# A change to a kernel

A Trainium2 kernel in raw Bass. Each change is traced through the code before it is run; then its result is given, and at the end why.

## The inputs

From the reference program:

~~~python
kernel_name = 'mk_flamingo_gated_d1_seqx_r2_4d1db9'
~~~

The reference program's inputs, by name, type and shape:

~~~text
x: float32 [8, 512, 512]
ctx_1024: float32 [8, 512, 512]
g_xattn: float32 [1]
g_ffn: float32 [1]
L0_xattn_Wq: float32 [512, 512]
L0_xattn_bq: float32 [512]
L0_xattn_Wk: float32 [512, 512]
L0_xattn_bk: float32 [512]
L0_xattn_Wv: float32 [512, 512]
L0_xattn_bv: float32 [512]
L0_xattn_Wo: float32 [512, 512]
L0_xattn_bo: float32 [512]
L0_ffn_Wr: float32 [512, 8]
L0_ffn_br: float32 [8]
L0_ffn_W1: float32 [8, 512, 2048]
L0_ffn_b1: float32 [8, 2048]
L0_ffn_W2: float32 [8, 2048, 512]
L0_ffn_b2: float32 [8, 512]
~~~

## The kernel

This version passes the check below. Parts that the changes do not touch are left out, as marked.

~~~python
import math
from contextlib import ExitStack
import concourse.bass as bass
from concourse import mybir
B, S, D = 8, 512, 512
H, HD = 16, 32
E, F = 8, 2048
N = B * S
CAP = math.ceil(1.2 * N / E)
P = 128
KT = D // P
NT = N // P
NG = H // 4
MT = F // P
C = -(-CAP // P)
CHUNK_ORDER = (C - 1,) + tuple(range(C - 1))
EPS = 1e-5
SX = 16.0
SW = 256.0
SQ = 16.0
SA = 64.0
f32, f16, bf16, i32 = mybir.dt.float32, mybir.dt.float16, mybir.dt.bfloat16, mybir.dt.int32
ALU = mybir.AluOpType
ACT = mybir.ActivationFunctionType
AX = mybir.AxisListType
VP = 5
# ... lines 27 to 34 stand in the diff
UNITS = 4 * NG
LAG_B, LAG_C = 6, 7
SLOTS = UNITS + LAG_C
LN_SLOT = 1
QK_FIRST, QK_SLOT = 4, (0, 1, 3, 4)
V_FIRST, V_SLOT = 2, (5, 6)
X2T_SLOT, PARTS_SLOT, LG_SLOT = 2, 4, 5
STORE_GROUP = 1
GROUP_END = [LAG_C + 4 * g + 3 for g in range(NG)]
PAIRS, PT_UNITS = 4, 5
SUMS = {10: (("pair", 0),), 12: (("pair", 1),), 14: (("pair", 2),), 16: (("pair", 3),), 17: (("unit", 8),),
        18: (("unit", 9), ("unit", 10)), 19: (("unit", 11),), 20: (("unit", 12), ("unit", 13)),
        21: (("unit", 14),), 22: (("unit", 15),)}
SUM_ORDER = [term for slot in sorted(SUMS) for term in SUMS[slot]]
SUM_COUNT = len(SUM_ORDER)
GROUP_SUMS = [[i for i, (kind, n) in enumerate(SUM_ORDER) if n // (2 if kind == "pair" else 4) == g] for g in range(NG)]
SUMS_END = [max(slot for slot in SUMS for term in SUMS[slot] if SUM_ORDER.index(term) in GROUP_SUMS[g]) for g in range(NG)]
GROUP_NORM = [16, 18, 20, 23]
GROUP_SPLIT = [17, 19, 21, 23]
X_NORM_SLOT = (5, 5, 6, 6)
def chunk_rows(c):
    return min(P, CAP - c * P)
def later_qk(s):
    return [QK_FIRST + j for j, slot in enumerate(QK_SLOT) if slot == s]
def sum_of_unit(u):
    return SUM_ORDER.index(("pair", u // 2) if u < 2 * PAIRS else ("unit", u))
def later_v(s):
    return [V_FIRST + j for j, slot in enumerate(V_SLOT) if slot == s]
# ... lines 63 to 65 left out
        self.before, self.per, self.at = [0] * 8, [0] * 8, {}
# ... lines 67 to 70 left out
        before, per, at = self.before, self.per, self.at
        self.before = [b + rounds * p for b, p in zip(before, per)]
# ... lines 73 to 77 left out
def layer_kernel(nc, x, ctx_in, g_x, g_f, Wq, bq, Wk, bk, Wv, bv, Wo, bo, Wr, br, W1, b1, W2, b2, out):
# ... lines 79 to 86 left out
    with stack:
        def sem(name):
            return stack.enter_context(nc.semaphore(name))
        def holder(es):
            return lambda name, shape, dt: es.enter_context(nc.sbuf_tensor(name, shape, dt))
        keep = holder(stack)
        ident = keep("ident", [P, P], f32)
# ... lines 94 to 102 left out
        psum = stack.enter_context(nc.psum_tensor("psum", [P, 8, 512], f32))
# ... lines 104 to 146 left out
        w1 = sb("w1", [P, 2, KT, F], f16)
        w2 = sb("w2", [P, 2, MT, D], f16)
        stage = sb("stage", [P, 2, F], f32)
        xg = sb("xg", [P, C, 2 * D], f16)
        xgT = sb("xgT", [P, 2 * KT, C * P], f16)
# ... lines 152 to 156 left out
        b1c = sb("b1c", [P, E, MT], f32)
        ident16 = sb("ident16", [P, P], f16)
        hot = sb("hot", [P, NT, P], bf16)
        iota_p = sb("iota_p", [P, P], bf16)
        slot_p = sb("slot_p", [P, E, NT], f32)
        c_of = sb("c_of", [P, E, NT], f32)
        parts = sb("parts", [P, E, NT, VP], bf16)
        c_row = sb("c_row", [P, C], f32)
        p_e = sb("p_e", [P, NT], f32)
        mask_e = sb("mask_e", [P, NT, C], bf16)
        val_e = sb("val_e", [P, NT, VW], bf16)
# ... lines 168 to 178 left out
        r = {n: free_rows[:, i * NT * E:(i + 1) * NT * E] for i, n in enumerate(names)}
        rs = {n: free_rows[:, len(names) * NT * E + i * NT:len(names) * NT * E + (i + 1) * NT]
              for i, n in enumerate("m1 z rz s1 m2 s2".split())}
        tile_no = sr("tile_no", [P, NT], f32)
        row_no = sr("row_no", [P, NT], f32)
# ... lines 184 to 199 left out
        hT = sb("hT", [P, 2, MT, CAP], f16)
# ... lines 201 to 251 left out
        def use(key, b):
            return use_last(key) if isinstance(b, int) and b == B - 1 else use_loop(key, b)
        def use_before(key, b):
            return use_last(key) if isinstance(b, int) and b == B else use_loop(key, b, back=1)
        bank_full = [sem(f"bank_full{i}") for i in range(8)]
        bank_read = [sem(f"bank_read{i}") for i in range(8)]
        def claim(pe, where, key, b=0):
            bank, n = where(key, b)
            if not (isinstance(n, int) and n == 0):
                pe.wait_ge(bank_read[bank], n)
            return psum[:, bank, :], bank_full[bank]
        def filled(eng, where, key, b=0):
            bank, n = where(key, b)
            eng.wait_ge(bank_full[bank], n + 1)
            return psum[:, bank, :], bank_read[bank]
        def read_by_last(where, key, b=0):
            bank, _ = where(key, b)
            return psum[:, bank, :], bank_read[bank]
# ... lines 270 to 300 left out
        r_in, r_consts, r_step, r_tanh, r_exp = (sem(n) for n in ("r_in", "r_consts", "r_step", "r_tanh", "r_exp"))
        bits_ready, masks_ready = sem("bits_ready"), sem("masks_ready")
        gT_full, cnt_ready, cnt_summed, next_ready, round_step = (
            sem(n) for n in ("gT_full", "cnt_ready", "cnt_summed", "next_ready", "round_step"))
# ... lines 305 to 309 left out
        chunk_hi = sem("chunk_hi")
        chunk_split = sem("chunk_split")
# ... lines 312 to 314 left out
        xg_in, xgT_full, xgT_read = sem("xg_in"), sem("xgT_full"), sem("xgT_read")
        xgT_in = sem("xgT_in")
        h_full, h_read, h_hi, h_ready = (sem(n) for n in ("h_full", "h_read", "h_hi", "h_ready"))
        y_full, b2_in, y_biased, y_ready, y_added = (sem(n) for n in ("y_full", "b2_in", "y_biased", "y_ready", "y_added"))
        block = stack.enter_context(nc.Block())
        PARTS = ((0, 0), (0, 1), (1, 0))
        ROWS = (("hi", "lo", "hi"), ("hi", "hi", "lo"))
        CHUNKS = ((0, 308), (308, CAP))
        def settle(eng):
            eng.sem_inc(settled, 1)
        def stack_heads(eng, b, i):
            which, m = QK_ORDER[i]
            n = "qk".index(which)
# ... lines 328 to 330 left out
            for rows, part in enumerate(ROWS[n]):
                src = qk_rows[n, m, ("hi", "lo").index(part)].rearrange("(j d) s -> d j s", j=4)
# ... lines 333 to 345 left out
        def bank16_rows(k):
            return psum[:, k, :].bitcast(f16).rearrange("p (i q) -> p i q", q=P)
        @block.sync
        def _(sp):
# ... lines 350 to 355 left out
            for n, v in enumerate((bq, bk, bv)):
# ... lines 357 to 384 left out
            def batch(b, first, last):
                if not last:
                    if first:
# ... lines 388 to 395 left out
                for g in range(NG):
                    sp.wait_ge(mrow_ready, NG * b + g + 1)
                    rows = stk[96:98, 0, 4 * g:4 * g + 4, :].rearrange("o h (t a q) -> o (h t) a q", t=KT, a=4)
                    for a in range(4):
                        sp.dma_start(rows[:, :, a, :], mrow[32 * a:32 * a + 32, g, :]).then_inc(mrow_in[g], 16)
                    if g == 0:
                        for i in range(QK_FIRST + 2, NQ):
                            stack_heads(sp, b, i)
                    if not last and g == NG - 1:
                        inputs_turned(b, 0)
                        inputs_turned(b, 1)
                    if g == STORE_GROUP:
                        if not first:
                            store_rows(b)
                            sp.wait_ge(x1_stored, 16 * KT * b)
                            sp.wait_ge(x2n_ready, KT * b)
                        settle(sp)
                        sp.dma_start(xres[:, :, :], x_b[b]).then_inc(xres_in, 16)
            batch(0, True, False)
            with sp.Fori(1, B - 1) as b:
                batch(b, False, False)
            batch(B - 1, False, True)
            store_rows(B)
            attention_over(sp)
            stores_over(sp)
# ... lines 421 to 427 stand in the diff
                for i in two:
                    chunk(8 * e + i, i, W1[e, i * P:(i + 1) * P, :], 1)
            def tokens_turned(n):
                sp.wait_ge(xg_in, 16 * C * n)
                settle(sp)
                sp.wait_ge(h_full, 2 * MT * n)
                settle(sp)
                for c in range(C):
                    sp.dma_start(xgT[:, :, c * P:(c + 1) * P], xg[:, c, :], transpose=True).then_inc(xgT_in, 16)
            for i in range(4):
                if i >= 2:
                    sp.wait_ge(chunk_in[i % 2], 16)
                sp.dma_start(first_stage(i), W1[0, i * P:(i + 1) * P, :]).then_inc(chunk_in[i % 2], 16)
            def expert(e, last):
                if isinstance(e, int) and e == 0:
                    for c in range(C):
                        sp.wait_ge(xg_first[c], 16)
                for i in range(4):
                    chunk(8 * e + 4 + i, i, W2[e, i * 4 * P:(i + 1) * 4 * P, :], 4)
                    if i == 1:
                        sp.wait_ge(y_biased, C * e)
                        sp.dma_start(b2b[:, :], b2[bass.ds(e, 1), :].to_broadcast((P, D))).then_inc(b2_in, 16)
                if not last:
                    w1_chunks(e + 1, (0, 1))
                    tokens_turned(e + 1)
# ... lines 453 to 458 left out
        def _(pool):
            g = nc.gpsimd
            g.memset(ident[:, :], 0.0).then_inc(ident_zero, 1)
# ... lines 462 to 465 left out
            g.affine_select(out=ident[:, :], in_=ident[:, :], compare_op=ALU.not_equal, fill=1.0, base=0,
# ... lines 467 to 482 left out
            g.tensor_copy(same_e[:, :].rearrange("p (t e) -> p t e", e=E),
                          expert_of[:, :].rearrange("p (o e) -> p o e", o=1).to_broadcast((P, NT // 2, E))).then_inc(masks_ready, 1)
            pool.wait_ge(masks_ready, 1)
            g.affine_select(out=rows_above[:, :].rearrange("p (t e) -> p t e", e=E),
                            in_=same_e[:, :].rearrange("p (t e) -> p t e", e=E), compare_op=ALU.is_gt, fill=0.0, base=0,
                            pattern=[[E, NT // 2], [0, E]], channel_multiplier=-1).then_inc(masks_ready, 1)
            def batch(b, first, last):
                heads_stacked(pool, b)
                for i, (which, m) in enumerate(QK_ORDER):
                    if i in (0, 2) and not first:
                        for tt in (i, i + 1):
                            inverse_deviation(1, tt, KT * b + (tt - KT))
                    n = "qk".index(which)
# ... lines 496 to 539 left out
            g.iota(tile_no[:, :], pattern=[[1, NT]], channel_multiplier=0, **iota).then_inc(r_consts, 1)
            g.iota(row_no[:, :], pattern=[[0, NT]], channel_multiplier=1, **iota).then_inc(r_consts, 1)
# ... lines 542 to 544 left out
            g.tensor_copy(ident16[:, :], ident[:, :]).then_inc(r_consts, 1)
            pool.wait_ge(r_consts, 9)
            for k, numbers in enumerate((tile_no, row_no)):
                g.tensor_copy(parts[:, :, :, k], numbers[:, :].rearrange("p (o t) -> p o t", o=1).to_broadcast(
                    (P, E, NT))).then_inc(r_consts, 1)
# ... lines 550 to 555 left out
            def gather(n):
                pool.wait_ge(tab_read, 2 * n + 2)
                if isinstance(n, int) and n == 1:
                    pool.wait_ge(xgT_full, C)
                elif not isinstance(n, int):
                    pool.wait_ge(xgT_in, 16 * C * n - 16 * C)
                settle(pool)
                for c in range(C):
                    landed = xg_first[c] if isinstance(n, int) and n == 0 else xg_in
# ... lines 565 to 568 left out
            def expert(e, last):
                if not last:
                    gather(e + 1)
                for i, c in enumerate(CHUNK_ORDER):
# ... lines 573 to 586 left out
        def _(act):
# ... lines 588 to 621 left out
            def batch(b, last):
                rows, parts, logits = router_copy(use, b, b)
                def queries_keys(i):
                    which, m = QK_ORDER[i]
                    n = "qk".index(which)
# ... lines 627 to 648 left out
                for t in range(SLOTS + 1):
# ... lines 650 to 661 left out
                    for hf in range(2):
                        if 0 <= u < UNITS:
# ... lines 664 to 670 left out
                            s.activation(pt_units[u % PT_UNITS][:, hf, :, :], psum[:, bank:bank + 2, :], ACT.Exp,
# ... lines 672 to 678 left out
                    if t in GROUP_END[:-1]:
                        gr = GROUP_END.index(t)
                        act.wait_ge(pv_done, UNITS * b + 4 * gr + 4)
                        act.wait_ge(norm_done, NG * b + max(gr - 1, 0))
                        s.activation(osum[:, gr % 2, 0, :], psum[:, 6, :], ACT.Copy).then_inc(osum_ready, 1)
                    if t in SUMS_END[:-1]:
                        gr = SUMS_END.index(t)
                        act.wait_ge(sums_done, SUM_COUNT * b + (GROUP_SUMS[gr][-1] + 1))
                        act.wait_ge(norm_done, NG * b + max(gr - 1, 0))
                        s.activation(osum[:, gr % 2, 1, :], psum[:, 7, :], ACT.Copy).then_inc(sums_ready, 1)
                    if last and t == GATING[0] + 1:
                        act.wait_ge(r_step, R_LOGITS)
                        s.activation(r["prob"][:, 0:T_LAST * E], r["d"][:, 0:T_LAST * E], ACT.Exp).then_inc(r_exp, 1)
                    if t in GROUP_SPLIT:
                        gr = GROUP_SPLIT.index(t)
# ... lines 694 to 703 left out
            for part, (t0, t1) in enumerate(LAST_PARTS):
# ... lines 705 to 711 left out
            act.wait_ge(r_step, R_GATES + R_LOGITS)
            s.activation(r["prob"][:, T_LAST * E:], r["d"][:, T_LAST * E:], ACT.Exp).then_inc(r_exp, 1)
            ps, read = filled(act, post, "b1")
            s.activation(b1c[:, :, :], ps[:, 0:P].rearrange("p (e m) -> p e m", e=E), ACT.Copy).then_inc(read, 1)
            def split_chunk(n, i, which):
                act.wait_ge(chunk_in[i % 2], 8 * n + 16 - 8 * (i % 2))
                dst = w1[:, 0, i, :] if which == 1 else w2[:, 0, 4 * i:4 * i + 4, :].rearrange("p k d -> p (k d)")
                s.activation(dst, stage[:, i % 2, :], ACT.Copy, scale=SW).then_inc(chunk_hi, 1)
            def first_hi(i):
                act.wait_ge(chunk_in[i % 2], 16 * (i // 2) + 16)
                s.activation(w1[:, 0, i, :], first_stage(i), ACT.Copy, scale=SW).then_inc(chunk_hi, 1)
            first_hi(0)
            first_hi(1)
            act.wait_ge(r_step, 2 * R_GATES)
            act.wait_ge(r_tanh, 1)
            gs = r["gs"][:, :].rearrange("p (t e) -> p e t", e=E)
            s.activation(r["gs"][:, :], r["g"][:, :], ACT.Copy, scale=tgf[:, 1:2]).then_inc(parts_ready, 1)
            for k in range(2, VP):
                if k == 2:
                    act.wait_ge(parts_ready, 1)
                else:
                    act.wait_ge(parts_left, k - 2)
                s.activation(parts[:, :, :, k], gs, ACT.Copy).then_inc(parts_ready, 1)
            first_hi(2)
            first_hi(3)
            copied(act, post, "b1")
            def expert(e, last):
# ... lines 739 to 751 stand in the diff
                    for i in range(4):
                        split_chunk(8 * e + 8 + i, i, 1)
            expert(0, False)
            with act.Fori(1, E - 1) as e:
                expert(e, False)
            expert(E - 1, True)
        @block.vector
        def _(dve):
            v = nc.vector
            v.memset(wr[:, :, :], 0.0).then_inc(wr_zero, 1)
            dve.wait_ge(consts_ready, 4)
            v.reduce_sum(pick[:, :], ident[:, :].rearrange("p (k e) -> p e k", e=32)[:, 0:E, :], AX.X).then_inc(pick_ready, 1)
            def norm_stats(which, tt, n, src):
                v.bn_stats(stats[:, which, tt, :], src).then_inc(ln_stats[which], 1)
                dve.wait_ge(ln_stats[which], n + 1)
                settle(dve)
                v.bn_aggr(mv[:, which, tt, :], stats[:, which, tt, :]).then_inc(ln_mv[which], 1)
            def normalise(which, tt, n, src, dst, done):
                dve.wait_ge(ln_rstd[which], n + 1)
                v.tensor_scalar(dst, src, mv[:, which, tt, 0:1], rstd[:, which, tt:tt + 1],
                                ALU.subtract, ALU.mult).then_inc(done, 1)
            v.reduce_sum(expert_of[:, :], ident[:, :].rearrange("p (t e) -> p e t", e=E), AX.X).then_inc(pick_ready, 1)
            dve.wait_ge(consts_ready, 6)
            for i in range(ROUNDS):
                v.tensor_scalar(bits[:, i, :], col_no[:, :], BITS - 2 - 2 * i, None, ALU.logical_shift_left).then_inc(bits_ready, 1)
# ... lines 777 to 808 left out
            def scaled_logits(t0, t1, n):
                ts = slice(t0, t1)
                logits = lg[:, 1:, :].rearrange("p b (t e) -> p (b t) e", e=E)
                v.scalar_tensor_tensor(d[:, ts, :], logits[:, ts, :], 1.0 / SX, each_tile(brb[:, :], t0, t1), ALU.mult, ALU.add).then_inc(r_step, 1)
                dve.wait_ge(r_step, n + 1)
                v.reduce_max(m1[:, ts], d[:, ts, :], AX.X).then_inc(r_step, 1)
                dve.wait_ge(r_step, n + 2)
                v.tensor_tensor(d[:, ts, :], d[:, ts, :], over_e(m1, t0, t1), ALU.subtract).then_inc(r_step, 1)
                dve.wait_ge(r_step, n + 3)
                v.scalar_tensor_tensor(score[:, ts, :], d[:, ts, :], 0.0, each_tile(first8[:, :], t0, t1), ALU.is_ge, ALU.mult).then_inc(r_step, 1)
            def first_choice(t0, t1, n):
                ts = slice(t0, t1)
                dve.wait_ge(r_step, n + 4)
                v.reduce_max(s1[:, ts], score[:, ts, :], AX.X).then_inc(r_step, 1)
                dve.wait_ge(r_step, n + 5)
                v.tensor_tensor(hot1[:, ts, :], score[:, ts, :], over_e(s1, t0, t1), ALU.is_equal).then_inc(r_step, 1)
                dve.wait_ge(r_exp, 1 if n == 0 else 2)
                v.reduce_sum(z[:, ts], prob[:, ts, :], AX.X).then_inc(r_step, 1)
                dve.wait_ge(r_step, n + 6)
                v.scalar_tensor_tensor(d[:, ts, :], hot1[:, ts, :], -FLOOR, d[:, ts, :], ALU.mult, ALU.add).then_inc(r_step, 1)
                dve.wait_ge(r_step, n + 7)
                v.reciprocal(rz[:, ts], z[:, ts]).then_inc(r_step, 1)
            def second_choice(t0, t1, n):
                ts = slice(t0, t1)
                dve.wait_ge(r_step, n + 8)
                v.reduce_max(m2[:, ts], d[:, ts, :], AX.X).then_inc(r_step, 1)
                dve.wait_ge(r_step, n + 9)
                v.tensor_tensor(prob[:, ts, :], prob[:, ts, :], over_e(rz, t0, t1), ALU.mult).then_inc(r_step, 1)
                dve.wait_ge(r_step, n + 10)
                v.tensor_tensor(d[:, ts, :], d[:, ts, :], over_e(m2, t0, t1), ALU.subtract).then_inc(r_step, 1)
                dve.wait_ge(r_step, n + 12)
                v.scalar_tensor_tensor(score[:, ts, :], d[:, ts, :], 0.0, each_tile(first8[:, :], t0, t1), ALU.is_ge, ALU.mult).then_inc(r_step, 1)
            def chosen_gates(t0, t1, n):
                ts = slice(t0, t1)
                dve.wait_ge(r_step, n + 13)
                v.reduce_max(s2[:, ts], score[:, ts, :], AX.X).then_inc(r_step, 1)
                dve.wait_ge(r_step, n + 14)
                v.tensor_tensor(hot2[:, ts, :], score[:, ts, :], over_e(s2, t0, t1), ALU.is_equal).then_inc(r_step, 1)
                dve.wait_ge(r_step, n + 15)
                v.tensor_tensor(hot1[:, ts, :], hot1[:, ts, :], hot2[:, ts, :], ALU.add).then_inc(r_step, 1)
                dve.wait_ge(r_step, n + R_GATES - 1)
                v.tensor_tensor(gate[:, ts, :], prob[:, ts, :], hot1[:, ts, :], ALU.mult).then_inc(r_step, 1)
            def batch(b, last):
# ... lines 852 to 856 left out
                def inverse_sums(g):
# ... lines 858 to 860 left out
                    else:
                        dve.wait_ge(sums_done, SUM_COUNT * b + SUM_COUNT)
                        dve.wait_ge(norm_done, NG * b + g)
                        sums = psum[:, 7, :]
                    v.transpose(turned_sums[:, :], sums).then_inc(sums_turned, 1)
                    dve.wait_ge(sums_turned, NG * b + g + 1)
                    own = mx[:, NT // 2 * g:NT // 2 * g + NT // 2]
# ... lines 868 to 870 left out
                    v.transpose(osum[:, g % 2, 1, :].rearrange("p (c k) -> p c k", k=32),
                                own.rearrange("p (c o) -> p c o", o=1).to_broadcast((P, NT // 2, 32))).then_inc(rinv_done, 1)
# ... lines 873 to 877 left out
                for t in range(SLOTS + 1):
# ... lines 879 to 909 left out
                    if t in GROUP_NORM:
                        g = GROUP_NORM.index(t)
# ... lines 912 to 916 left out
                        v.tensor_tensor(t32[:, :], osum[:, g % 2, 0, :] if g < NG - 1 else psum[:, 6, :], osum[:, g % 2, 1, :],
# ... lines 918 to 950 left out
            v.reduce_sum(group[:, :], ident[:, :].rearrange("p (j r) -> p r j", r=VW), AX.X).then_inc(select_ready, 1)
            scaled_logits(T_LAST, NT, R_GATES)
# ... lines 953 to 955 left out
            first_choice(T_LAST, NT, R_GATES)
            second_choice(T_LAST, NT, R_GATES)
            chosen_gates(T_LAST, NT, R_GATES)
            gates_T = psum[:, 2, 0:2 * P]
            dve.wait_ge(r_consts, R_CONSTS)
            dve.wait_ge(bits_ready, ROUNDS)
            dve.wait_ge(gT_full, 2)
            for i in range(ROUNDS):
# ... lines 964 to 977 left out
                v.scalar_tensor_tensor(chosen[:, :, 0:n], psum[:, 1, 0:4].rearrange("p (k o) -> p k o", o=1).to_broadcast((P, 4, n)),
# ... lines 979 to 983 left out
            for kind, compare in enumerate((ALU.is_gt, ALU.is_equal)):
                for half in range(2):
                    j = 2 * kind + half
                    with nc.allow_low_precision(reason="counts up to P, exact in bfloat16"):
                        v.tensor_scalar(marks[:, j, 1:P + 1], gates_T[:, half * P:(half + 1) * P], tau[:, :], None, compare,
                                        ALU.add, accum_out=totals[:, j:j + 1]).then_inc(marks_ready, 1)
            dve.wait_ge(rows_summed, 1)
            v.tensor_tensor(marks[:, :, 0:1], psum[:, 3, 0:4].rearrange("p (j o) -> p j o", o=1),
                            first_kept[:, :].rearrange("p (j o) -> p j o", o=1), ALU.add).then_inc(kept_step, 1)
            v.tensor_scalar(room[:, :], psum[:, 3, 4:5], -1.0, float(CAP), ALU.mult, ALU.add).then_inc(kept_step, 1)
# ... lines 994 to 1005 left out
            pos_e = by_expert(psum[:, 2, 0:NT * E])
# ... lines 1007 to 1013 left out
            def take_expert(n):
                dve.wait_ge(tab_summed, n)
                v.tensor_copy(p_e[:, :], slot_p[:, n, :]).then_inc(val_ready, 1)
                v.tensor_tensor(mask_e[:, :, :], c_of[:, n, :].rearrange("p (t o) -> p t o", o=1).to_broadcast((P, NT, C)),
                                c_row[:, :].rearrange("p (o c) -> p o c", o=1).to_broadcast((P, NT, C)),
                                ALU.is_equal).then_inc(val_ready, 1)
                dve.wait_ge(val_ready, 3 * n + 2)
                v.tensor_tensor(val_e[:, :, 0:VP * C].rearrange("p t (k c) -> p t k c", c=C),
                                mask_e[:, :, :].rearrange("p t (o c) -> p t o c", o=1).to_broadcast((P, NT, VP, C)),
                                parts[:, n, :, :].rearrange("p t (k o) -> p t k o", o=1).to_broadcast((P, NT, VP, C)),
                                ALU.mult).then_inc(val_ready, 1)
            def hot_rows(t):
                v.tensor_scalar(hot[:, t, :], iota_p[:, :], p_e[:, t:t + 1], None, ALU.is_equal).then_inc(hot_ready, 1)
            def copy_table(n):
                dve.wait_ge(tab_summed, n + 1)
                dve.wait_ge(tab_full, n)
                v.tensor_copy(by_tile[:, :], psum[:, 5, 0:P]).then_inc(tab_copied, 1)
            def read_table(n):
                dve.wait_ge(tab_full, n + 1)
                dve.wait_ge(idx_kept, 2 * n)
                if not (isinstance(n, int) and n < 2):
                    dve.wait_ge(xg_in, 16 * C * n - 16 * C)
                v.tensor_copy(idx_new[:, :], psum[:, 5, 256:256 + C]).then_inc(tab_read, 1)
                v.tensor_copy(gate_new[:, :], psum[:, 5, 256 + C:256 + 2 * C]).then_inc(tab_read, 1)
            def split_quarter(n, i, q, which):
                if q == 0:
                    dve.wait_ge(chunk_hi, n + 1)
                cols = slice(q * F // 4, (q + 1) * F // 4)
# ... lines 1042 to 1049 stand in the diff
            def copy_chunk(c):
                dve.wait_ge(xgT_full, c + 1)
                v.tensor_copy(xgT[:, :, c * P:(c + 1) * P], bank16_rows(6 + c % 2)).then_inc(xgT_read, 1)
            dve.wait_ge(parts_ready, VP - 1)
            take_expert(0)
            for t in range(NT):
                hot_rows(t)
# ... lines 1057 to 1091 stand in the diff
                    rows = chunk_rows(c)
                    if more >= 1 and i < 4:
                        for q in range(4):
                            split_quarter(8 * e + 8 + i, i, q, 1)
                    dve.wait_ge(y_full, C * e + i + 1)
                    dve.wait_ge(y_ready, C * e + i)
                    v.scalar_tensor_tensor(y32[0:rows, :], psum[0:rows, Y_BANK[i], :], 1.0 / SW, b2b[0:rows, :],
                                           ALU.mult, ALU.add).then_inc(y_biased, 1)
                    dve.wait_ge(y_biased, C * e + i + 1)
                    v.tensor_scalar(y[0:rows, c, :], y32[0:rows, :], gate_now[0:rows, c:c + 1], None, ALU.mult).then_inc(y_ready, 1)
            expert(0, 2)
            with dve.Fori(1, E - 2) as e:
                expert(e, 2)
            expert(E - 2, 1)
            expert(E - 1, 0)
        @block.tensor
        def _(pe):
            t_ = nc.tensor
            def product(dst, pairs):
                for i, (lhsT, rhs) in enumerate(pairs):
                    last = t_.matmul(dst, lhsT, rhs, start=(i == 0), stop=(i == len(pairs) - 1))
                return last
            def transposes(dst, srcs):
                for i, src in enumerate(srcs):
                    last = t_.transpose(dst[:, i * P:(i + 1) * P], src, ident[:, :])
# ... lines 1117 to 1121 left out
            t_.transpose(dst[:, 0:12], bias_rows[:, :], ident[0:12, 0:12]).then_inc(full, 1)
# ... lines 1123 to 1139 left out
            def router(where, b, n):
# ... lines 1141 to 1145 left out
                def parts():
# ... lines 1147 to 1150 left out
                    for kt in range(KT):
                        last = t_.matmul(dst[32 * kt:32 * kt + 32, :], wr[:, kt, :], x2nT[:, kt, :], start=True, stop=True)
                    last.then_inc(full, 1)
                def logits():
                    copied(pe, where, "lg_parts", b)
                    dst, full = claim(pe, where, "lg", b)
                    for tt in range(KT):
                        last = t_.matmul(dst[:, tt * E:(tt + 1) * E], lg_parts[:, tt * P:(tt + 1) * P], pick[:, :],
# ... lines 1159 to 1161 left out
            def batch(b, last_batch, first=False):
                rows, parts, logits = router(use, b, KT * b)
                def queries_keys(i, halves=range(2)):
                    which, m = QK_ORDER[i]
                    n = "qk".index(which)
                    if m == 0 and first:
                        for kt in range(KT):
                            copied(pe, pre, ("actT", n, kt))
                    if m == 0 and not first:
# ... lines 1171 to 1174 left out
                    for kt in [2 * half + j for half in halves for j in range(2)]:
                        for wp, xp in PARTS:
                            last = t_.matmul(psum[:, bank, :], wT[:, n, wp, kt, m * P:(m + 1) * P], actT[:, n, xp, kt, :],
                                             start=(kt == 0 and (wp, xp) == (0, 0)),
                                             stop=(kt == KT - 1 and (wp, xp) == (1, 0)))
                    if 1 in halves:
                        last.then_inc(bank_full[bank], 1)
                def scores(s, qt):
                    if s < UNITS:
                        dst, full = claim(pe, use, ("S", s, qt), b)
                        t_.matmul(dst, stk[0:96, 0, s, qt * P:(qt + 1) * P], stk[0:96, 1, s, :],
                                  start=True, stop=True).then_inc(full, 1)
                def less_maxima(u, hf):
                    if 0 <= u < UNITS:
                        g, kt = u // 4, u % 4
                        _, full = claim(pe, use, ("ST", u, hf), b)
                        for j in range(2):
                            h = 4 * g + 2 * hf + j
                            last = t_.matmul(psum[:, 2 + 2 * hf + j, :], stk[0:98, 1, h, kt * P:(kt + 1) * P],
                                             stk[0:98, 0, h, :], start=True, stop=True)
                        last.then_inc(full, 1)
                def with_values(u):
                    if 0 <= u < UNITS:
                        g, kt = u // 4, u % 4
                        for j in range(4):
                            h = 4 * g + j
                            last = t_.matmul(psum[32 * j:32 * j + 32, 6, :], v32[:, kt, HD * h:HD * h + HD],
                                             pt_units[u % PT_UNITS][:, j // 2, j % 2, :], start=(kt == 0), stop=(kt == KT - 1))
                        last.then_inc(pv_done, 1)
                def with_ones(s):
                    for kind, n in SUMS.get(s, ()):
                        i = SUM_ORDER.index((kind, n))
                        terms = next(t for t in GROUP_SUMS if i in t)
                        gr = GROUP_SUMS.index(terms)
# ... lines 1209 to 1213 left out
                        for j in range(4):
                            last = t_.matmul(psum[32 * j:32 * j + 32, 7, :], ones32[:, :], src[:, j // 2, j % 2, :],
                                             start=(i == terms[0]), stop=(i == terms[-1]))
                        last.then_inc(sums_done, 1)
                def values(tt, halves=range(2)):
# ... lines 1219 to 1221 left out
                    for kt in [2 * half + j for half in halves for j in range(2)]:
                        for xp, wp in PARTS:
                            last = t_.matmul(psum[:, bank, :], actT[:, 1, xp, kt, tt * P:(tt + 1) * P], wT[:, 2, wp, kt, :],
                                             start=(kt == 0 and (xp, wp) == (0, 0)),
                                             stop=(kt == KT - 1 and (xp, wp) == (1, 0)))
                    if 1 in halves:
                        last.then_inc(bank_full[bank], 1)
                def filling(s, half):
                    for i in later_qk(s):
                        queries_keys(i, (half,))
                    if s == X2T_SLOT:
                        rows((2 * half, 2 * half + 1))
                    if (s, half) == (PARTS_SLOT, 1):
                        parts()
                    for tt in later_v(s):
                        values(tt, (half,))
                    if (s, half) == (LG_SLOT, 1):
# ... lines 1239 to 1243 left out
                if first:
# ... lines 1245 to 1280 left out
                for gs in (range(KT - 1), range(KT - 1, KT)):
                    for tt in range(KT):
# ... lines 1283 to 1285 left out
                        for kt in gs:
                            if tt == 0:
                                pe.wait_ge(a_ready, NG * b + kt + 1)
                            for ap, wp in PARTS:
                                last = t_.matmul(psum[:, bank, :], aT[:, ap, kt, tt * P:(tt + 1) * P], wT[:, 3, wp, kt, :],
                                                 start=(kt == 0 and (ap, wp) == (0, 0)),
                                                 stop=(kt == KT - 1 and (ap, wp) == (1, 0)))
                        if gs[0] == KT - 1:
                            last.then_inc(bank_full[bank], 1)
            batch(0, False, True)
            with pe.Fori(1, B - 1) as b:
                batch(b, False)
            batch(B - 1, True)
            def keep_clock(times):
                for _ in range(times):
                    t_.matmul(psum[:, 7, :], wT[:, 0, 0, 0, 0:P], wT[:, 0, 0, 0, :], start=True, stop=True)
            keep_clock(14)
            for tt in range(KT):
                pe.wait_ge(x2n_ready, KT * (B - 1) + tt + 1)
                dst, full = claim(pe, post, ("x2T", tt))
                transposes(dst, [x2n[:, tt, kt * P:(kt + 1) * P] for kt in range(KT)]).then_inc(full, 1)
                keep_clock((6, 1, 2, 0)[tt])
            dst_lg, lg_full = claim(pe, post, "lg")
            for part, (t0, t1) in enumerate(LAST_PARTS):
                copied(pe, post, ("x2T", t1 - 1))
                dst, full = claim(pe, post, ("lg_parts", part))
                for kt in range(KT):
                    last = t_.matmul(dst[32 * kt:32 * kt + 32, 0:(t1 - t0) * P], wr[:, kt, :], x2nT[:, kt, t0 * P:t1 * P],
                                     start=True, stop=True)
                last.then_inc(full, 1)
            for part, (t0, t1) in enumerate(LAST_PARTS):
                copied(pe, post, ("lg_parts", part))
                for tt in range(t0, t1):
# ... lines 1319 to 1330 stand in the diff
                pe.wait_ge(cnt_ready, 3 * i + 3)
                t_.matmul(psum[:, 1, 0:4], same_e[:, :], cnt[:, :], start=True, stop=True).then_inc(cnt_summed, 1)
            pe.wait_ge(marks_ready, 4)
            t_.matmul(psum[:, 3, 0:4:2], rows_above[:, :], totals[:, 0:4:2], start=True, stop=True)
            t_.matmul(psum[:, 3, 1:4:2], rows_above[:, :], totals[:, 1:4:2], start=True, stop=False)
            t_.matmul(psum[:, 3, 1:4:2], same_e[:, :], totals[:, 0:4:2], start=False, stop=True)
            t_.matmul(psum[:, 3, 4:5], same_e[:, :], totals[:, 0:1], start=True, stop=False)
            t_.matmul(psum[:, 3, 4:5], same_e[:, :], totals[:, 1:2], start=False, stop=True).then_inc(rows_summed, 1)
            pe.wait_ge(kept_step, 6)
            for half in range(2):
                t_.transpose(psum[:, 2, half * P:(half + 1) * P], pos[:, half, :], ident[:, :]).then_inc(pos_full, 1)
            def table(n):
                pe.wait_ge(val_ready, 3 * n + 3)
                if not (isinstance(n, int) and n == 0):
                    pe.wait_ge(y_biased, C * n - C)
                for t in range(NT):
                    j = t % 4
                    if j == 0:
                        pe.wait_ge(hot_ready, NT * n + t + 4)
                    mm = t_.matmul(psum[32 * j:32 * j + 32, 5, 0:P], val_e[:, t, :], hot[:, t, :],
                                   start=(t < 4), stop=(t >= NT - 4))
                mm.then_inc(tab_summed, 1)
            def select_slots(n):
                pe.wait_ge(tab_copied, n + 1)
                t_.matmul(psum[:, 5, 256:256 + 2 * C], by_tile[:, :], select[:, :], start=True, stop=True).then_inc(tab_full, 1)
            table(0)
            pe.wait_ge(select_ready, 3)
            select_slots(0)
# ... lines 1359 to 1399 stand in the diff
                    if i == 0:
                        pe.wait_ge(y_biased, C * e)
                    elif i == 1:
                        if not last:
                            pe.wait_ge(tab_read, 2 * e + 4)
                    else:
                        pe.wait_ge(y_biased, C * e + i - 1)
                    for k in range(MT):
                        if i == 0:
                            pe.wait_ge(h_ready, MT * e + k + 1)
                            pe.wait_ge(chunk_split, 4 * (8 * e + 4) + k + 1)
                        for hp, wp in PARTS:
                            mm = t_.matmul(psum[0:rows, Y_BANK[i], :], hT[:, hp, k, c * P:c * P + rows], w2[:, wp, k, :],
                                           start=(k == 0 and (hp, wp) == (0, 0)), stop=(k == MT - 1 and (hp, wp) == (1, 0)))
                    mm.then_inc(y_full, 1)
            expert(0, False)
            with pe.Fori(1, E - 1) as e:
                expert(e, False)
            expert(E - 1, True)
BITS = 30
WHOLE = 1.5 * 2 ** 23
ROUNDS = BITS // 2
FAR = 1024
FLOOR = 3.0e38
R_CONSTS = 13
R_LOGITS = 3
R_GATES = 17
# ... lines 1427 to 1444 left out
~~~

## The check

Each version is built for the chip and then run in the instruction-level simulator with its race detector on. The run must end, and the outputs must be finite and agree with the reference within bounds. A version can fail by a data race, a semaphore race, a deadlock, NaN or inf, wrong values, a read of memory that it has not written, or a refusal by the build. The simulator fills memory that was never written with NaN and refuses most reads of bytes that still belong to an earlier tile.

## Change 1, to the kernel above

~~~diff
--- before.py
+++ after.py
@@ -27,8 +27,14 @@
 LAST_PARTS = ((0, 2), (2, 4))
 VW = 32
 TABLE_M, SELECT_M, TAKE_M = 4, 6, 8
+FIRST_HOT_M, FIRST_TABLE_M, FIRST_SELECT_M, FIRST_TAKE_M = 4, 10, 12, 12
 T_LAST = NT - KT
 GATING = (17, 19, 21, 22)
+FIRST_LOWS = ((0, 1), (0, 2), (0, 3), (1, 1), (2, 1), (3, 1), (1, 2), (1, 3), (2, 2), (3, 2), (2, 3), (3, 3))
+FIRST_LOWS_M = {0: (6, 8), 1: (8, 10), 2: (10, 12)}
+FIRST_FREE = [4 + FIRST_LOWS.index((i, 3)) + 1 for i in range(2)]
+FIRST_COLUMNS = [4 + max(FIRST_LOWS.index((i, q)) for i in range(4)) + 1 for q in range(1, 4)]
+FIRST_H = ((0, 0), (1, 0), (0, 1), (1, 1))
 Y_BANK = (4, 5, 4, 5, 4)
 NQ = 8
 QK_ORDER = [("q", 0), ("k", 0), ("q", 1), ("k", 1), ("q", 2), ("k", 2), ("q", 3), ("k", 3)]
@@ -421,7 +427,7 @@
             sp.dma_start(b1_rows[:, :], b1.rearrange("e (m p) -> (e m) p", p=P)).then_inc(b1_in, 16)
             def chunk(n, i, src, parts):
                 if not (isinstance(n, int) and n < 2):
-                    sp.wait_ge(chunk_split, 4 * n - 4)
+                    sp.wait_ge(chunk_split, FIRST_FREE[n - 4] if isinstance(n, int) and n < 6 else 4 * n - 4)
                 dst = stage[:, i % 2, :].rearrange("p (k d) -> p k d", k=parts)
                 sp.dma_start(dst, src.rearrange("(k p) d -> p k d", p=P)).then_inc(chunk_in[i % 2], 16)
             def w1_chunks(e, two):
@@ -739,13 +745,14 @@
                 for m in range(MT):
                     act.wait_ge(h_ready, MT * e + max(m - 3, 0))
                     for ch, (c0, c1) in enumerate(CHUNKS):
-                        act.wait_ge(h_full, 2 * MT * e + 2 * m + ch + 1)
+                        order = FIRST_H.index((m, ch)) if isinstance(e, int) and e == 0 and m < 2 else 2 * m + ch
+                        act.wait_ge(h_full, 2 * MT * e + order + 1)
                         settle(act)
                         s.activation(h32[:, m % 4, c0:c1], psum[:, (2 * m + ch) % 4, 0:c1 - c0], ACT.Silu,
                                      scale=1.0 / (SX * SW), bias=b1c[:, e, m:m + 1]).then_inc(h_read, 1)
                     act.wait_ge(h_read, 2 * MT * e + 2 * m + 2)
                     s.activation(hT[:, 0, m, :], h32[:, m % 4, :], ACT.Copy).then_inc(h_hi, 1)
-                    if m % 4 == 0:
+                    if m % 4 == (2 if isinstance(e, int) and e == 0 else 0):
                         act.wait_ge(y_full, C * e)
                         split_chunk(8 * e + 4 + m // 4, m // 4, 2)
                 if not last:
@@ -1042,8 +1049,7 @@
                 part = [w1[:, j, i, cols] if which == 1 else w2[:, j, 4 * i + q, :] for j in range(2)]
                 v.scalar_tensor_tensor(part[1], stage[:, i % 2, cols], SW, part[0], ALU.mult, ALU.subtract).then_inc(chunk_split, 1)
             def first_lo(i, q):
-                if q == 0:
-                    dve.wait_ge(chunk_hi, i + 1)
+                dve.wait_ge(chunk_hi, i + 1)
                 cols = slice(q * F // 4, (q + 1) * F // 4)
                 v.scalar_tensor_tensor(w1[:, 1, i, cols], first_stage(i)[:, cols], SW, w1[:, 0, i, cols],
                                        ALU.mult, ALU.subtract).then_inc(chunk_split, 1)
@@ -1057,35 +1063,46 @@
             copy_table(0)
             read_table(0)
             for i in range(4):
-                for q in range(4):
-                    first_lo(i, q)
-                    if i >= 2 and q % 2 == 1:
-                        copy_chunk(2 * (i - 2) + q // 2)
-            copy_chunk(C - 1)
-            take_expert(1)
-            for t in range(NT):
-                hot_rows(t)
+                first_lo(i, 0)
+            for c in range(C):
+                copy_chunk(c)
+            for i, q in FIRST_LOWS[:6]:
+                first_lo(i, q)
             def expert(e, more):
+                first = isinstance(e, int) and e == 0
+                table_m = FIRST_TABLE_M if first else TABLE_M
+                select_m = FIRST_SELECT_M if first else SELECT_M
+                late = 3 if first else 1
+                take_m, rows_m = (FIRST_TAKE_M, 8) if first else (TAKE_M, 4)
                 for m in range(MT):
                     dve.wait_ge(h_hi, MT * e + m + 1)
                     v.tensor_tensor(hT[:, 1, m, :], h32[:, m % 4, :], hT[:, 0, m, :], ALU.subtract).then_inc(h_ready, 1)
-                    if m >= 1:
-                        split_quarter(8 * e + 4 + (m - 1) // 4, (m - 1) // 4, (m - 1) % 4, 2)
+                    if first:
+                        for i, q in FIRST_LOWS[slice(*FIRST_LOWS_M.get(m, (0, 0)))]:
+                            first_lo(i, q)
+                    if m >= late:
+                        split_quarter(8 * e + 4 + (m - late) // 4, (m - late) // 4, (m - late) % 4, 2)
+                    if first and FIRST_HOT_M <= m < FIRST_HOT_M + 4:
+                        if m == FIRST_HOT_M:
+                            take_expert(1)
+                        for t in range((m - FIRST_HOT_M) * 8, (m - FIRST_HOT_M) * 8 + 8):
+                            hot_rows(t)
                     if m == TABLE_M:
                         dve.wait_ge(y_added, 16 * C * e)
                         dve.wait_ge(tab_read, 2 * e + 2)
                         v.tensor_copy(idx_now[:, :], idx_new[:, :]).then_inc(idx_kept, 1)
                         v.tensor_copy(gate_now[:, :], gate_new[:, :]).then_inc(idx_kept, 1)
-                    if m == TABLE_M + 1 and more >= 1:
+                    if m == table_m + 1 and more >= 1:
                         copy_table(e + 1)
-                    if m == SELECT_M + 1 and more >= 1:
+                    if m == select_m + 1 and more >= 1:
                         read_table(e + 1)
-                    if m >= TAKE_M and more >= 2:
-                        if m == TAKE_M:
+                    if m >= take_m and more >= 2:
+                        if m == take_m:
                             take_expert(e + 2)
-                        for t in range((m - TAKE_M) * 4, (m - TAKE_M) * 4 + 4):
+                        for t in range((m - take_m) * rows_m, (m - take_m) * rows_m + rows_m):
                             hot_rows(t)
-                split_quarter(8 * e + 4 + 3, 3, 3, 2)
+                for k in range(MT - late, MT):
+                    split_quarter(8 * e + 4 + k // 4, k // 4, k % 4, 2)
                 dve.wait_ge(b2_in, 16 * e + 16)
                 dve.wait_ge(idx_kept, 2 * e + 2)
                 for i, c in enumerate(CHUNK_ORDER):
@@ -1319,12 +1336,12 @@
                     last = t_.matmul(dst_lg[:, tt * E:(tt + 1) * E], lg_parts[:, tt * P:(tt + 1) * P], pick[:, :],
                                      start=True, stop=True)
             last.then_inc(lg_full, 1)
+            pe.wait_ge(r_step, 2 * R_GATES)
+            for half in range(2):
+                t_.transpose(psum[:, 2, half * P:(half + 1) * P], r["g"][:, half * P:(half + 1) * P], ident[:, :]).then_inc(gT_full, 1)
             pe.wait_ge(b1_in, 16)
             dst, full = claim(pe, post, "b1")
             t_.transpose(dst[:, 0:P], b1_rows[:, :], ident[:, :]).then_inc(full, 1)
-            pe.wait_ge(r_step, 2 * R_GATES)
-            for half in range(2):
-                t_.transpose(psum[:, 2, half * P:(half + 1) * P], r["g"][:, half * P:(half + 1) * P], ident[:, :]).then_inc(gT_full, 1)
             pe.wait_ge(masks_ready, 2)
             pe.wait_ge(r_consts, R_CONSTS)
             for i in range(ROUNDS):
@@ -1359,41 +1376,53 @@
             def keep_busy(times):
                 for _ in range(times):
                     t_.matmul(psum[:, 4, :], w1[:, 0, 0, 0:P], w1[:, 0, 0, 0:512], start=True, stop=True)
-            pe.wait_ge(chunk_hi, 1)
-            keep_busy(8)
-            for c in range(C):
+            def turn_chunk(c):
                 pe.wait_ge(xg_first[c], 16)
                 if c >= 2:
                     pe.wait_ge(xgT_read, c - 1)
                 for i in range(2 * KT):
                     last = t_.transpose(bank16_rows(6 + c % 2)[:, i, :], xg[:, c, i * P:(i + 1) * P], ident16[:, :])
                 last.then_inc(xgT_full, 1)
-                keep_busy(2)
+            def hidden(e, m, chs, lows):
+                for kt in range(KT):
+                    if lows:
+                        pe.wait_ge(chunk_split, 4 * (8 * e + kt + 1) if not (isinstance(e, int) and e == 0) else kt + 1 if m == 0 else FIRST_COLUMNS[m // 4 - 1])
+                    for wp, xp in PARTS:
+                        for ch in chs:
+                            c0, c1 = CHUNKS[ch]
+                            mm = t_.matmul(psum[:, (2 * m + ch) % 4, 0:c1 - c0], w1[:, wp, kt, m * P:(m + 1) * P],
+                                           xgT[:, KT * xp + kt, c0:c1], start=(kt == 0 and (wp, xp) == (0, 0)),
+                                           stop=(kt == KT - 1 and (wp, xp) == (1, 0)))
+                            if kt == KT - 1 and (wp, xp) == (1, 0):
+                                mm.then_inc(h_full, 1)
+            pe.wait_ge(chunk_hi, 1)
+            keep_busy(8)
+            for c in range(3):
+                turn_chunk(c)
+                if c < 2:
+                    keep_busy(2)
+            pe.wait_ge(xgT_read, 3)
+            hidden(0, 0, (0,), True)
+            for c in range(3, C):
+                turn_chunk(c)
+            hidden(0, 1, (0,), False)
+            pe.wait_ge(xgT_read, C)
+            for m in range(2):
+                hidden(0, m, (1,), False)
             def expert(e, last):
-                for m in range(MT):
+                first = isinstance(e, int) and e == 0
+                for m in range(2 if first else 0, MT):
                     if m == 0:
-                        if isinstance(e, int) and e == 0:
-                            pe.wait_ge(xgT_read, C)
-                        else:
-                            pe.wait_ge(xgT_in, 16 * C * e)
+                        pe.wait_ge(xgT_in, 16 * C * e)
                     for ch in range(2):
                         if m >= 2:
                             pe.wait_ge(h_read, 2 * MT * e + 2 * m + ch - 3)
                         else:
                             pe.wait_ge(h_read, 2 * MT * e)
-                    for kt in range(KT):
-                        if m == 0:
-                            pe.wait_ge(chunk_split, 4 * (8 * e + kt + 1))
-                        for wp, xp in PARTS:
-                            for ch, (c0, c1) in enumerate(CHUNKS):
-                                mm = t_.matmul(psum[:, (2 * m + ch) % 4, 0:c1 - c0], w1[:, wp, kt, m * P:(m + 1) * P],
-                                               xgT[:, KT * xp + kt, c0:c1], start=(kt == 0 and (wp, xp) == (0, 0)),
-                                               stop=(kt == KT - 1 and (wp, xp) == (1, 0)))
-                                if kt == KT - 1 and (wp, xp) == (1, 0):
-                                    mm.then_inc(h_full, 1)
-                    if not last and m == TABLE_M:
+                    hidden(e, m, (0, 1), m == 0 or (first and m % 4 == 0))
+                    if not last and m == (FIRST_TABLE_M if first else TABLE_M):
                         table(e + 1)
-                    if not last and m == SELECT_M:
+                    if not last and m == (FIRST_SELECT_M if first else SELECT_M):
                         select_slots(e + 1)
                 for i, c in enumerate(CHUNK_ORDER):
                     rows = chunk_rows(c)
~~~

### Trace

1. Hunks in order.
- Constants: FIRST_HOT/TABLE/SELECT/TAKE_M, FIRST_LOWS, FIRST_LOWS_M, FIRST_FREE, FIRST_COLUMNS, FIRST_H.
- SP `chunk`: the chunk_split thresholds for n = 4, 5; buffer `stage`.
- ACT expert: h_full thresholds for e=0, m<2; `split_chunk` moves from m%4==0 to m%4==2 for e=0 (w2, chunk_hi).
- DVE `first_lo`: waits chunk_hi for every q.
- DVE prologue and expert: order of first_lo, copy_chunk, take_expert(1), hot_rows, table steps, split_quarter.
- PE: gate transposes (bank 2, gT_full) move ahead of the b1 transpose.
- PE prologue and expert: turn_chunk, `hidden`, early (m, ch) products in banks 0-3, table and select at m=10 and m=12.

2. Constants. FIRST_LOWS indices: (0,3)=2, (1,1)=3, (2,1)=4, (3,1)=5, (1,3)=7, (3,2)=9, (3,3)=11. FIRST_FREE = [7, 12]. FIRST_COLUMNS = [10, 14, 16]. DVE raises chunk_split 1..4 by first_lo(i,0), 5..10 by FIRST_LOWS[:6], 11-12 at m=0, 13-14 at m=1, 15-16 at m=2. Every pair appears once, and the total is the old 16.

3. SP stages. Is chunk 4 loaded over stage 0 while it is still read? Its wait of 7 follows (0,3), the last quarter of chunk 0. Chunk 5's 12 follows (1,3). The first loads of i=2, 3 wait only `chunk_in[i % 2], 16`, with no wait for a split, so they must use another place than stage 0 and 1. The definition of first_stage is left out. Chunk 6 waits 20 and chunk 7 waits 24; the first four w2 quarters give 17..20 and the next four 21..24, so the slots are free. For chunk_in[0], chunk 4 follows chunk_split 7, hence chunk_hi 4, hence i=2 has landed: no two DMAs share the semaphore in flight.

4. Where do first_stage(2), (3) lie? Their quarters are now read as late as DVE m=2, so a home in hT or w2[:,0] could meet an ACT write that the old threshold of 16 kept away. No printed line places them there. A home in w2[:,1] would be overwritten by DVE's own split_quarter, which starts only at `m >= late` = 3. This remains unprinted and is not counted as a fault.

5. w2 splits. DVE runs k=m-3: m=3 gives k=0, m=15 gives k=12, then `range(13, 16)`. Sixteen quarters in order. q=0 for n=4, 5, 6, 7 falls at m=3, 7, 11, 15 and waits chunk_hi 5, 6, 7, 8; ACT supplies them at m=2, 6, 10, 14. Cycle? ACT m=10 needs chunk 6, which needs chunk_split 20, from DVE m=6, which needs h_hi 7 from ACT m=6. ACT m=14 needs 24 from DVE m=10. Both lie behind it, so nothing loops.

6. PE prologue. Chunks 0, 1 and 2 are turned; chunk 2 waits xgT_read 1. Then `xgT_read, 3` makes columns 0..383 valid, and ch 0 reads 0..307. hidden(0,0,(0,)) waits chunk_split kt+1, exactly first_lo(kt,0), whose 512 columns cover m=0..3. DVE issues these four before copy_chunk(0), so no circular wait exists. Chunk 3 reuses bank 7 after xgT_read 2 and chunk 4 bank 6 after 3. DVE's writes of columns 384 and up do not overlap the reads. The ch 1 products, columns 308..614, follow `pe.wait_ge(xgT_read, C)`.

7. h_full. PE completes (0,0), (1,0), (0,1), (1,1) as 1..4. The Trainium skill's page on TensorE says matmuls start and complete in program order. ACT waits 1, 3 for m=0 and 2, 4 for m=1, matching FIRST_H. From m=2 it waits 2m+ch+1; the sum is 4+28=32, the value tokens_turned expects.

8. Banks 0-3. The early writes are banks 0, 2, 1, 3. Earlier DVE reads of banks 1, 2 and 3 precede its copies, so xgT_read 3 orders them. ACT's b1 read precedes first_hi, whose chunk_hi 4 precedes xgT_read. At m=2, h_read 1 and 2 free banks 0 and 1; at m=3, 3 and 4 free banks 2 and 3. Each bank's accumulation group opens once with start.

9. Later w1 columns. m=4 waits 10 (all q=1), m=8 waits 14 (all q=2), m=12 waits 16. DVE supplies them before the loop, at m=1 and at m=2. Does m=8 stall DVE m=1? That needs only h_hi 2, already behind PE. The lo quarters being written and the columns PE reads are disjoint.

10. Expert 1's table. take_expert(1) at DVE m=4 waits tab_summed 1, so val_e and hot are free. Hot rows 8×4=32=NT at m=4..7. PE table(1) after m=10 needs hot_ready up to 64 and val_ready 6; DVE needs h_hi 8 for them, available from earlier products. copy_table(1) at m=11 waits tab_summed 2; select_slots(1) after m=12 waits tab_copied 2, for which DVE needs only h_hi 12. read_table(1) at m=13 waits tab_full 2 and idx_kept 2, the latter set at m=4. take_expert(2) at m=12 follows tab_summed 2; its 32 rows fill m=12..15.

11. Bank 5. table(1) starts after DVE's read_table(0) through val_ready. The output product i=1 writes bank 5 after tab_read 4. Pool's gather(1) waits tab_read 4 and xgT_full 5; neither waits on it in turn. `hT` lows and chunk_split 17..32 reach PE's y loop, and the last three quarters depend on no y product.

12. Moved b1 transpose. Cycle suspected: ACT waits for b1 before first_hi, and PE now waits `r_step, 2 * R_GATES` first. DVE's 34th r_step needs r_exp 2, issued by ACT before its b1 wait. Increments per part are 4+5+4+4=17, so 34 is reached. Could b1 overwrite bank 2 after the gates? The post map is left out; in the older order a b1 in bank 2 would have been overwritten by the gates with no wait for ACT's read, so bank 2 is not its place.

13. Middle experts. With symbolic e, late=1, take_m=8, rows_m=4, table 4, select 6, lows only at m=0 with 4(8e+kt+1): the old values. `m == 0` waits xgT_in 16·C·e, never reached for e=0.

14. Weighing. All printed counts close, no cycle appears, and each bank has an ordering wait. The riskiest new access is the early product on half of xgT, closed by `pe.wait_ge(xgT_read, 3)`; the residue is the unprinted place of first_stage(2), (3), a possible race. A pass is forecast.

Verdict before the run: it passes the check (chance of passing: 75 in 100).

### Result

The version passed the check. It also gave the right result on a Trainium2 chip.

## Why change 1 passed

A near version deadlocked:

~~~text
DeadlockException: Deadlock detected!
simulate(): machine quiescent with 18 timeline(s) still parked — deadlock:
  core 0 I-1220: parked on SemWait { wait: SyncWait { sync_type: semaphore, id: 223, ant_name: Some("tab_read"), wait_mode: sem_ge_imm, wait_value: Some(4), wait_reg: None }, receive_overhead_ns: 8 }
  core 0 I-2232: parked on SemWait { wait: SyncWait { sync_type: semaphore, id: 213, ant_name: Some("chunk_in0"), wait_mode: sem_ge_imm, wait_value: Some(48), wait_reg: None }, receive_overhead_ns: 8 }
[cut]
~~~

From that version to this one (the hunks that bear on the fault; 2 others are left out):

~~~diff
--- before.py
+++ after.py
@@ -31,6 +31,8 @@
 T_LAST = NT - KT
 GATING = (17, 19, 21, 22)
-FIRST_FREE = (13, 14)
-FIRST_LOWS = {0: ((0, 2), (1, 2)), 1: ((2, 2), (3, 2)), 2: ((0, 3), (1, 3)), 3: ((2, 3), (3, 3))}
+FIRST_LOWS = ((0, 1), (0, 2), (0, 3), (1, 1), (2, 1), (3, 1), (1, 2), (1, 3), (2, 2), (3, 2), (2, 3), (3, 3))
+FIRST_LOWS_M = {0: (6, 8), 1: (8, 10), 2: (10, 12)}
+FIRST_FREE = [4 + FIRST_LOWS.index((i, 3)) + 1 for i in range(2)]
+FIRST_COLUMNS = [4 + max(FIRST_LOWS.index((i, q)) for i in range(4)) + 1 for q in range(1, 4)]
 FIRST_H = ((0, 0), (1, 0), (0, 1), (1, 1))
 Y_BANK = (4, 5, 4, 5, 4)
@@ -751,5 +753,5 @@
                     act.wait_ge(h_read, 2 * MT * e + 2 * m + 2)
                     s.activation(hT[:, 0, m, :], h32[:, m % 4, :], ACT.Copy).then_inc(h_hi, 1)
-                    if m % 4 == 0:
+                    if m % 4 == (2 if isinstance(e, int) and e == 0 else 0):
                         act.wait_ge(y_full, C * e)
                         split_chunk(8 * e + 4 + m // 4, m // 4, 2)
@@ -1065,10 +1067,11 @@
             for c in range(C):
                 copy_chunk(c)
-            for i in range(4):
-                first_lo(i, 1)
+            for i, q in FIRST_LOWS[:6]:
+                first_lo(i, q)
             def expert(e, more):
                 first = isinstance(e, int) and e == 0
                 table_m = FIRST_TABLE_M if first else TABLE_M
                 select_m = FIRST_SELECT_M if first else SELECT_M
+                late = 3 if first else 1
                 take_m, rows_m = (FIRST_TAKE_M, 8) if first else (TAKE_M, 4)
                 for m in range(MT):
@@ -1076,8 +1079,8 @@
                     v.tensor_tensor(hT[:, 1, m, :], h32[:, m % 4, :], hT[:, 0, m, :], ALU.subtract).then_inc(h_ready, 1)
                     if first:
-                        for i, q in FIRST_LOWS.get(m, ()):
+                        for i, q in FIRST_LOWS[slice(*FIRST_LOWS_M.get(m, (0, 0)))]:
                             first_lo(i, q)
-                    if m >= 1:
-                        split_quarter(8 * e + 4 + (m - 1) // 4, (m - 1) // 4, (m - 1) % 4, 2)
+                    if m >= late:
+                        split_quarter(8 * e + 4 + (m - late) // 4, (m - late) // 4, (m - late) % 4, 2)
                     if first and FIRST_HOT_M <= m < FIRST_HOT_M + 4:
                         if m == FIRST_HOT_M:
~~~

The break is the ring SP, ACT, DVE around `stage`. SP may refill it with chunk 4 only after DVE's lows; DVE's in-loop lows need ACT's `h_hi`; ACT stops in `split_chunk` until chunk 4 lands.

In the near version `FIRST_FREE = (13, 14)`, with 8 lows before the loop and 2 more at DVE m=0, so `chunk_split` stood at 10. ACT split chunk 4 already at m=0 (`m % 4 == 0`), waiting for 8·4+16 = 48. That is the message's `chunk_in0`, `wait_value: Some(48)`. `chunk_split` 13 lay at DVE m=1, behind `h_hi` 2, which ACT could not reach. DVE's `split_quarter` at m=1, needing `chunk_hi` 5, would have closed a second ring. The parked `tab_read` 4 is likely Pool's gather for expert 1, downstream.

Here `FIRST_LOWS[:6]` puts (0, 3) before the loop: `FIRST_FREE[0]` is 7 and 10 lows precede expert 0. Chunk 5's 12 comes at DVE m=0, needing only `h_hi` 1 in that loop. ACT splits at m=2 and m=6, and `late = 3` makes DVE ask for `chunk_hi` 5 at m=3. The rule, from code and message: a refill wait must be met by work that precedes the consumer of that refill.

The trace in hindsight. The forecast was right. Steps 2, 3 and 5 decided it: 7 and 12 for the refills, splits at m=2, 6, 10, 14. Step 5 tested for cycles only at m=10 and m=14; the ring that broke the near version, here chunks 4 and 5 against ACT m=2 and m=6, was never closed explicitly, though its numbers stand in steps 2 and 3.

Step 10 leaves out a wait in "for which DVE needs only h_hi 12". At m=11 `split_quarter` precedes `copy_table`, so DVE also waits for `chunk_hi` 7. ACT raises it at m=10, ahead of `h_hi` 12 in its own order, so no ring results.

Step 4 rested on the unprinted place of `first_stage`, and step 12 on the unprinted post map. The clean run settles both for this version.

To carry over. When buffer refills are tied to work moved inside a loop, take each early refill's threshold, find the iteration that reaches it, and check that no engine needs that refill in order to get there.
